# A change to a kernel

A Trainium2 kernel in raw Bass for eight cores. Each change is traced through the code before it is run; then its result is given, and at the end why.

## The inputs

From the reference program:

~~~python
kernel_name = 'mk_vit_tower_d1_tok_img2048_r4_9c4b92'
~~~

The reference program's inputs, by name, type and shape, before any split over the cores:

~~~text
x: float32 [16, 192, 64, 2]
L0_tok_log_dt: float32 [192]
L0_tok_B_ri: float32 [192, 64, 2]
L0_tok_inv_A_real: float32 [192, 64]
L0_tok_A_imag: float32 [192, 64]
L0_attn_qk_w: float32 [512, 512]
L0_attn_vg_w: float32 [1024, 512]
L0_attn_o_w: float32 [512, 512]
L0_attn_a_w: float32 [16, 512]
L0_attn_b_w: float32 [16, 512]
L0_attn_b_bias: float32 [16]
L0_attn_beta_bias: float32 [16]
L0_attn_A_log: float32 [16]
L0_attn_dt_bias: float32 [16]
L0_attn_q_conv_w: float32 [256, 1, 4]
L0_attn_k_conv_w: float32 [256, 1, 4]
L0_attn_v_conv_w: float32 [512, 1, 4]
L0_ffn_gate_up_packed: int32 [2816, 64]
L0_ffn_gate_up_scales: float16 [4, 2816]
L0_ffn_down_packed: int32 [512, 176]
L0_ffn_down_scales: float16 [11, 512]
~~~

## The kernel

This version passes the check below. Parts that the changes do not touch are left out, as marked.

~~~python
import math
from contextlib import ExitStack
import concourse.bass as bass
from concourse import mybir
F32 = mybir.dt.float32
F16 = mybir.dt.float16
F8 = mybir.dt.float8e4
I32 = mybir.dt.int32
ALU = mybir.AluOpType
ACT = mybir.ActivationFunctionType
X = mybir.AxisListType.X
CORES = 8
P = 128
B = 2
T = 192
C = 512
N = 64
H, DK, DV = 16, 16, 32
TC = P // B
NCH = T // TC
SUB = 16
NS = TC // SUB
HH, H8 = 2, 8
U = B * HH
KC = C // P
TAPS = 4
HIST = TAPS - 1
NM = 8
# ... lines 29 to 32 left out
NA, NB = 16, 32
HT = T // 2
TP = 16
PC = TC // (2 * TP)
# ... lines 37 to 39 left out
FROM_PSUM, ROOM_IN_PSUM = 4, 5
SAMPLES = U * NS
PAIR, COLS = 2 * SUB, 3 * 2 * SUB
# ... lines 43 to 49 left out
EPS_LN, EPS_L2, EPS_O, EPS_Y = 1e-5, 1e-6, float(2.0 ** -23), 1e-6
PZ = 2 * SUB + 4
FP8_SCALE = 64.0
# ... lines 53 to 63 left out
IN_BANK_6 = OUT_BANK.count(6)
RSQRT_FIRST = -(2.0 ** (-13 / 27))
RSQRT_BITS = 0x5EF9DF25 - (1 << 31)
# ... lines 67 to 73 stand in the diff
UNPACK_AFTER = {2: 0, 3: 1, 6: 5, 7: 6, 4: 3}
UP_HALF = UPW // 2
EARLY = (NS - 1) * H8
SPAN = EARLY + NS * H8
PAIRS = [(m, min(2, KF - m)) for m in range(0, KF, 2)]
def program(nc, ins, out):
    ctx = ExitStack()
    def sb(name, shape, dt=F32):
        return ctx.enter_context(nc.sbuf_tensor(name, shape, dt))
    def sem(name):
        return ctx.enter_context(nc.semaphore(name))
# ... lines 85 to 91 stand in the diff
        by_row = by_row.rearrange("p (z n) -> p z n", z=4)
        lower = lower.rearrange("p (k i j) -> p k i j", k=2, j=SUB)
        taps = taps.rearrange("p (m q) -> p m q", q=TAPS)
        shift = sb("shift", [P, 2], I32)
        decay_rate = sb("decay_rate", [P, 1])
# ... lines 97 to 107 left out
        htok, xn, xT = sb("htok", [P, NCH, C]), sb("xn", [P, C]), sb("xT", [P, KC, P])
        hsb, sq = sb("hsb", [P, C]), xn
# ... lines 110 to 112 left out
        gate = sb("gate", [P, KC, P])
        arena = sb("arena", [P, SAMPLES * COLS + SAMPLES * 2 * PAIR])
        tpk = arena[:, 0:SAMPLES * COLS].rearrange("p (n x) -> p n x", x=COLS)
        kksb = arena[:, SAMPLES * COLS:].rearrange("p (n x) -> p n x", x=2 * PAIR)
# ... lines 117 to 120 left out
        kkp, zp = sb("kkp", [P, SUB, PAIR]), sb("zp", [P, 4, SUB])
        inv, inv_t = sb("inv", [P, 2, SUB]), sb("inv_t", [P, 2, SUB])
        mask_q = sb("mask_q", [P, SUB, SUB])
        gw = sb("gw", [P, 12, SUB])
        gp = sb("gp", [P, 2, 2 * SUB])
# ... lines 126 to 128 left out
        zsb = am[0:2 * H, 0:P]
# ... lines 130 to 147 left out
                code_, scale_ = own[:, k * C:(k + 1) * C], own[:, 2 * C + k * C // 2:2 * C + (k + 1) * C // 2]
                nib = own[:, 3 * C:4 * C]
            return code_.bitcast(I32), scale_.bitcast(F16), nib.bitcast(I32), width
# ... lines 151 to 157 stand in the diff
        def sems(prefix, names):
            return [sem(prefix + n) for n in names.split()]
        const_in, weights_in, exp_in, set_in, x_in, dve_set, sin_in, sin_out = sems("", "const_in weights_in exp_in set_in x_in dve_set sin_in sin_out")
        code_in = [sem("code_in%d" % q) for q in range(len(TILES))]
        unpacked, dve_decoded, pool_decoded = (sem(n) for n in ("unpacked", "dve_decoded", "pool_decoded"))
# ... lines 163 to 171 stand in the diff
        o_sq, o_on, o_g, o_att, o_res = sems("o_", "sq on g att res")
        f_xn, f_xTp, f_xT, f_gu, f_sg, f_hid, f_y, f_sy, f_res, f_out = sems("f_", "xn xTp xT gu sg hid y sy res out")
        dve_done, pool_done, act_done = sem("dve_done"), sem("pool_done"), sem("act_done")
        N_CONST = 2
        def sp_order(made, fetch, load, evacuate, pairwise, invert, samplewise, down):
# ... lines 177 to 209 stand in the diff
            codes(0)
            rights(2)
            normalise(0)
            codes(5)
            rights(3)
# ... lines 215 to 221 stand in the diff
            normalise(1)
            masks(0)
            take(0, 1)
            invert(0)
            flip(0)
# ... lines 227 to 230 left out
            renew(0, 0)
            resid(0, 1)
            codes(7)
            renew(0, 1)
            resid(0, 2)
# ... lines 236 to 242 stand in the diff
            growth(1)
            attend(0)
            take(1, 1)
            spans(1)
            codes(3)
# ... lines 248 to 257 left out
            resid(1, 0)
            hidden(0, 5)
            codes(4)
            renew(1, 0)
            resid(1, 1)
# ... lines 263 to 269 stand in the diff
            resid(1, 3)
            renew(1, 3)
            output(1)
            gated(1)
            spans(2)
# ... lines 275 to 305 left out
        def pool_order(lefts, codes):
# ... lines 307 to 312 left out
            codes(1)
            codes(6)
            codes(2)
            lefts(5)
# ... lines 317 to 329 stand in the diff
            take(0, 0)
            gates(0)
            half(3)
            act_qk(0)
            sums(0)
# ... lines 335 to 344 stand in the diff
            half(4)
            opened(0)
            turn(1)
            solve(0)
            start(0, 0)
            start(0, 1)
            take(1, 0)
# ... lines 352 to 363 stand in the diff
            evacuate(1, 1)
            rotate(0)
            spans(1)
            sums(1)
# ... lines 368 to 379 left out
            take(2, 0)
            gates(2)
# ... lines 382 to 389 stand in the diff
            down(0)
            evacuate(2, 1)
            spans(2)
            sums(2)
# ... lines 394 to 510 left out
        def counted(order, names):
            before, passed = {}, dict.fromkeys(names, 0)
            def noting(name):
                def piece(*at_):
                    before[(name, *at_)] = dict(passed)
                    passed[name] += 1
# ... lines 517 to 525 stand in the diff
            if q < UP_PIECES:
                sides = lambda a: a.rearrange("p (a n) -> p a n", a=2)
                return [(sides(wgu[:, k, :])[:, :, q * UP_HALF:(q + 1) * UP_HALF], sides(value[:, k:4 * UPW:4]), sides(scale)) for k in range(KC)]
# ... lines 529 to 532 left out
        def decoded_before(engine, q):
            passed = DECODE[:DECODE.index(q) + 1]
            engine.wait_ge(dve_decoded, sum(DVE_TILES[p] for p in passed))
            engine.wait_ge(pool_decoded, sum(POOL_TILES[p] for p in passed))
# ... lines 537 to 543 left out
        def diagonals_read(engine, q):
            if q == 3:
# ... lines 546 to 555 stand in the diff
            if m < 4:
                return cv[:, m, :].rearrange("p (b t) -> p b t", b=B), lambda a: a
            there = by_sample(cv[:, 4:8, :].rearrange("p m r -> p (m r)"))[:, (m - 4) // 2, (m - 4) % 2]
            return there.rearrange("p (b s) i -> p b s i", b=B), lambda a: a.rearrange("p b (s i) -> p b s i", i=SUB)
# ... lines 560 to 564 left out
        def _(sp):
            sp.dma_start(exps, ins["exps"]).then_inc(exp_in, 16)
            sp.dma_start(xri, ins["x"]).then_inc(x_in, 16)
            sp.dma_start(consts[:], ins["consts"]).then_inc(const_in, 16)
            sp.dma_start(shift[:], ins["shift"]).then_inc(const_in, 16)
            for dst, name in ((wqkv, "wqkv"), (wg, "wg"), (wo, "wo")):
                sp.dma_start(dst[:], ins[name].rearrange("(k p) n -> p k n", p=P)).then_inc(weights_in, 16)
            sp.dma_start(wab[:], ins["wab"].rearrange("(k p) n -> p k n", p=P)).then_inc(weights_in, 16)
            def load_codes(q):
                k = q % 2
                words_, scale, _, _ = cut(q)
                if q in FREED_BY:
                    decoded_before(sp, FREED_BY[q])
                if q < UP_PIECES:
                    cols = slice(q * UPW, (q + 1) * UPW)
                    for half in range(2):
                        sp.dma_start(words_[half * N:(half + 1) * N], ins["gup"][:, cols]).then_inc(code_in[q], 16)
                        for g in range(KC):
                            at_ = half * N + g * 16
                            sp.dma_start(scale[at_:at_ + 16], ins["gus"][g:g + 1, cols].to_broadcast([16, UPW])).then_inc(code_in[q], 16)
                elif q == UP_PIECES:
                    sp.wait_ge(a_h, NCH * PC)
                    sp.dma_start(words_[:, 0:C], ins["dnp"][0:P, :]).then_inc(code_in[q], 16)
                    for g in range(8):
                        sp.dma_start(scale[g * 16:g * 16 + 16, 0:C], ins["dns"][g:g + 1, :].to_broadcast([16, C])).then_inc(code_in[q], 16)
                else:
                    y = q - UP_PIECES - 1
# ... lines 592 to 615 stand in the diff
            def samplewise(c):
                sp.wait_ge(p_out, 16 * (c + 1))
                if c >= 2:
                    sp.wait_ge(r_o, NS * (c - 1))
                src = pzd[c].rearrange("(n h) i x -> (h i) n x", h=H8)
                sp.dma_start(pzh[:, c % 2], src).then_inc(p_in, 16)
            def down(c):
                sp.wait_ge(f_res, c + 1)
# ... lines 624 to 631 stand in the diff
        def _(dve):
            count = [0]
            def go(i):
                count[0] += 1
                i.then_inc(dve_done, 1)
            def settle():
                dve.wait_ge(dve_done, count[0])
            def step(i):
                go(i)
                settle()
# ... lines 642 to 767 left out
            dve.tensor_tensor(first[:, 0], x1[:, 0], x2[:, 0], ALU.subtract).then_inc(a_first, 1)
            dve.scalar_tensor_tensor(first[:, 1], x1[:, 1], -1.0, x2[:, 1], ALU.mult, ALU.subtract).then_inc(a_first, 1)
# ... lines 770 to 776 stand in the diff
                right = rights_[:, i % 2]
                if i >= 2:
                    dve.wait_ge(a_h, i - 1)
                dve.wait_ge(a_neg, 1)
                table, spare = right_powers if i < FROM_PSUM else powers, room if i < ROOM_IN_PSUM else ee
# ... lines 782 to 793 left out
            def lefts(i):
# ... lines 795 to 809 left out
            def codes(q):
# ... lines 811 to 852 left out
            def triangle(a, size):
                each = a.rearrange("p (g x) -> p g x", x=17 * 2 * size)
# ... lines 855 to 861 stand in the diff
                    dve.wait_ge(b_tap, NM * (c - 1) + 4 * half + 4)
                ms = range(4 * half, 4 * half + 4)
                for q in range(1, TAPS if c else 0):
                    for m in ms:
                        there, like = conv_rows(m)
                        i = dve.scalar_tensor_tensor(there, like(cb[:, m, :, q:q + TC]), taps[:, m, q:q + 1], there, ALU.mult, ALU.add)
                        i.then_inc(b_conv, 1) if half == 0 and (q, m) == (TAPS - 1, ms[-1]) else go(i)
# ... lines 869 to 873 left out
                    mixed = cv[:, 4:8, :].rearrange("p m r -> p (m r)") if c else ps[:, 4, :]
                    dve.transpose(vt[:].rearrange("p n v -> p (n v)"), mixed).then_inc(b_vadd, 1)
# ... lines 876 to 895 stand in the diff
                for n in range(4):
                    a, b = gp[:, n % 2], gp[:, (n + 1) % 2]
                    step(dve.tensor_tensor(b[:, SUB:], a[:, SUB:], a[:, SUB - 2 ** n:2 * SUB - 2 ** n], ALU.add))
                total = gp[:, 0, SUB:]
                step(dve.tensor_tensor(dec[:], total.unsqueeze(1).to_broadcast(full), total.unsqueeze(2).to_broadcast(full), ALU.subtract))
                dve.tensor_scalar(dec[:], dec[:], 0.0, None, ALU.min).then_inc(p_dif, 1)
            def masks(c):
# ... lines 903 to 913 left out
                step(dve.tensor_tensor(dec[:], dec[:], lower[:, 0].rearrange("p i j -> p j i"), ALU.mult))
                dve.tensor_tensor(dec[:], dec[:], gw[:, 10, :].unsqueeze(1).to_broadcast(full), ALU.mult).then_inc(p_mask, 1)
            def flip(c):
# ... lines 917 to 923 stand in the diff
                step(dve.tensor_copy(tm[:, 16:256:34], am[:, 16:256:34]))
                (ta, tb, to), (_, _, ao) = triangle(tm[:], 2), triangle(am[:], 2)
                by_a, by_b = (a[:, :, 1:2, 0].to_broadcast([P, 4, 2]) for a in (ta, tb))
                turn = xm[:, 0:8].rearrange("p (g i) -> p g i", i=2)
# ... lines 928 to 952 left out
            def unit_parts(c, s):
                here = slice(s, SAMPLES, NS)
                grown = [pzh[:, c % 2, here, 2 * SUB + x:2 * SUB + x + 1].to_broadcast([P, U, DV]) for x in (1, 2, 3)]
                return (here, lambda a: a.rearrange("p (u v) -> p u v", u=U), *grown)
            def resid(c, s):
                n = NS * c + s
                here, by_unit, grown_k, _, decay = unit_parts(c, s)
# ... lines 960 to 963 left out
                dve.tensor_tensor(rr[:], carry[:, 0], vsb[:, c % 2, here, :], ALU.subtract).then_inc(r_r, 1)
                dve.wait_ge(r_s, n)
                step(dve.tensor_tensor(carry[:, 1], state[:], decay, ALU.mult))
            def renew(c, s):
                n = NS * c + s
                here, by_unit, _, grown_q, _ = unit_parts(c, s)
                dve.wait_ge(r_zk, n + 1)
                dve.tensor_tensor(state[:], carry[:, 1], by_unit(ps[:, 3, 0:P]), ALU.subtract).then_inc(r_s, 1)
                step(dve.tensor_tensor(carry[:, 2], by_unit(ps[:, 3, P:2 * P]), grown_q, ALU.mult))
                dve.wait_ge(o_on, c)
                dve.tensor_tensor(osb[:, here, :], carry[:, 2], by_unit(ps[:, 3, 2 * P:3 * P]), ALU.subtract).then_inc(r_o, 1)
            def output(c):
                total, root, spare = norms[:, 0], norms[:, 1], norms[:, 2]
                dve.wait_ge(o_sq, c + 1)
# ... lines 978 to 984 stand in the diff
                    rsqrt(root, total, spare)
                step(dve.tensor_tensor(osb[:], osb[:], root.unsqueeze(2).to_broadcast([P, SAMPLES, DV]), ALU.mult))
                dve.transpose(yy[:], osb[:].rearrange("p n v -> p (n v)")).then_inc(o_on, 1)
            def gated(c):
                dve.wait_ge(o_on, c + 1)
                dve.wait_ge(b_gate, c + 1)
# ... lines 991 to 993 left out
                for g in range(HH):
                    there, opened = (a[:, 2 * g:2 * g + 2, :].rearrange("p h (n i) -> p h n i", i=SUB) for a in (of, gate))
                    i = dve.tensor_tensor(there, by_sample(yy[:])[:, g], opened, ALU.mult)
                i.then_inc(o_g, 1)
            def attend(c):
                dve.wait_ge(o_att, c + 1)
                dve.tensor_tensor(htok[:, c, :], htok[:, c, :], ps[:, OUT_BANK[c], :], ALU.add).then_inc(o_res, 1)
# ... lines 1001 to 1008 left out
            def down(c):
                st = stat[:, c, 1]
                dve.wait_ge(f_sy, c + 1)
                if ("down", c) not in ROOT_ON_ACT:
# ... lines 1013 to 1019 stand in the diff
            def go(i):
                count[0] += 1
                i.then_inc(pool_done, 1)
            def settle():
                pool.wait_ge(pool_done, count[0])
            def step(i):
                go(i)
                settle()
            def lefts(i):
# ... lines 1029 to 1052 left out
            def codes(q):
# ... lines 1054 to 1061 left out
        def _(act):
# ... lines 1063 to 1065 left out
            def table(name):
                if loaded[0] != name:
                    act.preload_act_table_set(name)
                    loaded[0] = name
            def step(i):
                count[0] += 1
                i.then_inc(act_done, 1)
                act.wait_ge(act_done, count[0])
# ... lines 1074 to 1084 left out
            act.activation(powers[:, 3:13:3, :], powers[:, 4:14:3, :], ACT.Copy, scale=-1.0).then_inc(a_neg, 1)
            act.wait_ge(a_pow, 5)
            act.wait_ge(a_neg, 1)
            act.activation(right_powers, powers[:, 0:14, 0:FROM_PSUM * TP], ACT.Copy).then_inc(a_ps, 1)
            act.wait_ge(a_pow, 8)
            act.activation(powers[:, 16:26:3, :], powers[:, 15:25:3, :], ACT.Copy, scale=-1.0).then_inc(a_neg, 1)
            act.wait_ge(a_neg, 2)
            act.wait_ge(a_first, 2)
            act.activation(left_powers, powers[:, 14:26, DVE_LEFTS[0] * TP:(DVE_LEFTS[0] + 1) * TP], ACT.Copy).then_inc(a_ps, 1)
            act.wait_ge(const_in, 16 * N_CONST)
            def diagonals(half):
                for m in range(4 * half, 4 * half + 4):
                    for q in range(TAPS):
# ... lines 1098 to 1115 stand in the diff
                act.wait_ge(l_sum, n["act_qk"])
                act.wait_ge(f_xTp, n["attend"])
                act.wait_ge(f_sy, n["down"])
            def normalise(c):
# ... lines 1120 to 1122 left out
                act.wait_ge(n_scale, before_dve["normalise", c]["normalise"] + before_dve["normalise", c]["attend"] + 1)
                by_root(c, 0)
                rows_used("normalise", c)
                act.activation(xn[:], htok[:, c, :], ACT.Identity, scale=st[:, 9:10], bias=st[:, 11:12]).then_inc(b_xn, 1)
            def turn(c):
                act.wait_ge(b_xTp, c + 1)
                act.wait_ge(b_gp, c)
                act.wait_ge(b_qkv, 2 * c)
                act.wait_ge(b_ab, c)
                act.activation(xT[:].rearrange("p k r -> p (k r)"), ps[:, 4, :], ACT.Copy).then_inc(b_xT, 1)
            def taken(c, half):
                ms = slice(4 * half, 4 * half + 4)
                act.wait_ge(b_qkv, 2 * c + half + 1)
                act.activation(cb[:, ms, :, HIST:], ps[:, 5 - half, :].rearrange("p (m b t) -> p m b t", m=4, b=B), ACT.Copy).then_inc(b_cb, 1)
# ... lines 1137 to 1142 left out
            def take(c, half):
# ... lines 1144 to 1152 left out
            def act_qk(c):
# ... lines 1154 to 1160 left out
            def expand(c):
# ... lines 1162 to 1164 left out
                for which in (1, 0):
                    src = cv[:, 2 * which:2 * which + 2, :].rearrange("p g (n i) -> p g n i", i=SUB)
                    for h in range(2):
                        dst = kq[:, c % 2, :, which, h * SUB:(h + 1) * SUB].rearrange("p (g n) i -> p g n i", g=HH)
                        act.activation(dst, src, ACT.Copy, scale=pairs[:, h:h + 1]).then_inc(k_bd, 1)
            def solve(c):
                act.wait_ge(p_in, 16 * (c + 1))
                act.wait_ge(r_z, HH * c)
                for h in range(2):
                    dst = tpk[:, :, 0:2 * PAIR].rearrange("p n (z x) -> p n z x", z=2)[:, :, :, h * SUB:(h + 1) * SUB]
                    src = pzh[:, c % 2, :, 0:2 * SUB].rearrange("p n (z x) -> p n z x", z=2)
                    act.activation(dst, src, ACT.Copy, scale=pairs[:, h:h + 1]).then_inc(r_sol, 1)
            def sums(c):
# ... lines 1178 to 1181 left out
                inverse_root(inv[:], zp[:, 2:4, :], total, 1.0, eps[:, 1:2]).then_inc(l_in, 1)
            def gates(c):
                act.wait_ge(b_ab, c + 1)
# ... lines 1185 to 1193 stand in the diff
                if c >= 2:
                    act.wait_ge(r_r, NS * (c - 1))
                act.activation(vsb[:, c % 2], vt[:], ACT.Silu).then_inc(v_sb, 1)
            def opened(c):
                table(SILU_SET)
# ... lines 1199 to 1212 stand in the diff
                act.activation(dec[:], dec[:], ACT.Exp).then_inc(p_dec, 1)
# ... lines 1214 to 1220 stand in the diff
                for q in range(2):
                    i = act.activation(dst[:, :, q], src[:, :, q], ACT.Copy)
                i.then_inc(k_sb, 1)
            def start(c, g):
                if c >= 2:
                    act.wait_ge(r_zk, NS * (c - 1))
                act.wait_ge(r_z, HH * c + g + 1)
                act.activation(zz[:, c % 2, g * B * NS:(g + 1) * B * NS, :].rearrange("p n x -> p (n x)"), ps[:, 1 + g, :], ACT.Copy).then_inc(r_zp, 1)
            def output(c):
                act.wait_ge(r_o, NS * (c + 1))
                act.wait_ge(o_g, c)
# ... lines 1232 to 1238 stand in the diff
                if ("attend", c) in ROOT_ON_ACT:
                    table(EXP_SET)
                act.wait_ge(n_scale, before_dve["attend", c]["normalise"] + before_dve["attend", c]["attend"] + 1)
# ... lines 1242 to 1244 left out
                act.activation(xn[:].rearrange("p (k s w) -> p k s w", k=KC, s=2), src, ACT.Identity, scale=st[:, 9:10], bias=st[:, 11:12]).then_inc(f_xn, 1)
            def rotate(c):
                act.wait_ge(f_xTp, c + 1)
                act.wait_ge(f_gu, len(PAIRS) * c)
                act.activation(x2T[:].rearrange("p k r -> p (k r)"), ps[:, OUT_BANK[c], :], ACT.Copy).then_inc(f_xT, 1)
            def hidden(c, j):
# ... lines 1251 to 1256 left out
                act.activation(sg[:, n % 2, 0:w * P], ps[:, 4 + n % 2, 0:w * P], ACT.Silu, scale=FP8_SCALE).then_inc(f_sg, 1)
            def down(c):
# ... lines 1259 to 1262 left out
                rows_used("down", c)
                squares = act.activation(xn[:], ps[:, 6, :], ACT.Square, accum_out=st[:, 12:13])
                if ("down", c) in ROOT_ON_ACT:
# ... lines 1266 to 1272 stand in the diff
            pe.wait_ge(dve_set, 1)
            def emptied_4(*piece):
                n = before_pe[piece]
                pe.wait_ge(b_xT, n["normalise"])
                pe.wait_ge(b_cb, n["project"] // 2 * 2)
                pe.wait_ge(b_vadd, n["conv"] // 2)
                if n["hidden"]:
                    pe.wait_ge(f_hid, (n["hidden"] + 1) // 2 * 2 - 1)
            def emptied_5(*piece):
                n = before_pe[piece]
                pe.wait_ge(l_in, n["sums"])
                pe.wait_ge(b_silu, min(n["conv"], 1))
                if n["project"]:
                    pe.wait_ge(b_cb, (n["project"] + 1) // 2 * 2 - 1)
                pe.wait_ge(f_hid, n["hidden"] // 2 * 2)
# ... lines 1288 to 1294 stand in the diff
                pe.wait_ge(f_res, n["down"])
            def emptied_for_attend(*piece):
# ... lines 1297 to 1299 left out
                else:
                    n = before_pe[piece]
                    pe.wait_ge(a_hsb, 2 * NCH)
                    pe.wait_ge(o_res, n["attend"])
                    pe.wait_ge(f_xT, n["rotate"])
# ... lines 1305 to 1312 left out
            def tok(i):
# ... lines 1314 to 1321 left out
                for t in range(TP):
                    g, q = t % 4, i % PC * (TP // 4) + t // 4
                    for r in range(2):
                        for h in range(2):
                            part = slice(h * N, (h + 1) * N)
                            dst = ps[32 * g:32 * g + 32, 7 * h, 2 * P + q * NB:2 * P + (q + 1) * NB]
                            x = pe.matmul(dst, lefts_[part, i % 2, r, t, :], rights_[part, i % 2, r, t, :], start=(r == 0), stop=(r == 1))
                x.then_inc(a_h, 1)
            def normalise(c):
# ... lines 1331 to 1341 left out
            def conv(half):
# ... lines 1343 to 1345 left out
                for m in range(4 * half, 4 * half + 4):
                    if half:
                        dst = by_sample(ps[:, 4, :])[:, m // 2 % 2, m % 2].rearrange("p (b s) i -> p b s i", b=B)
                    else:
                        dst = ps[:, 5, m * P:(m + 1) * P].rearrange("p (b s i) -> p b s i", b=B, i=SUB)
# ... lines 1351 to 1353 left out
            def ab(c):
# ... lines 1355 to 1358 left out
            def spread(c):
# ... lines 1360 to 1367 left out
            def opened(c):
# ... lines 1369 to 1374 left out
            def sums(c):
# ... lines 1376 to 1383 left out
            def gram(c):
# ... lines 1385 to 1432 left out
            def attend(c):
# ... lines 1434 to 1436 left out
            def rotate(c):
# ... lines 1438 to 1460 left out
            def down(c):
# ... lines 1462 to 1466 left out
def kernel(**inputs):
# ... lines 1468 to 1478 left out
        return np.concatenate(sides, axis=2).reshape(-1, FG)
    def by_side(a):
        return np.moveaxis(a.reshape(*a.shape[:-1], NCH, 2, HT // NCH), -2, 0).reshape(2, *a.shape[:-1], HT)
    def by_pair(a):
        return np.tile(a.reshape(HH, 1, 1, H8), (1, B, NS, 1)).reshape(P, 1)
# ... lines 1484 to 1494 left out
    consts = {
        "ident": np.eye(P), "pairs": p[:, None] // SUB % 2 == np.arange(2)[None, :],
        "by_head": EARLY + p[:, None] // DK == np.arange(SPAN)[None, :],
        "by_row": np.concatenate([(p[:, None] // H8 == z) & (EARLY + p[:, None] % H8 == np.arange(SPAN)[None, :]) for z in range(4)], axis=1),
# ... lines 1499 to 1505 stand in the diff
    each = [{"x": np.ascontiguousarray(np.moveaxis(by_side(x[c * B:(c + 1) * B].transpose(2, 3, 0, 1)), -2, -1).reshape(P, 2, HT, B))} for c in range(CORES)]
    shapes = {**host, **each[0]}
    aps = {k: nc.dram_tensor("in_" + k, v.shape, mybir.dt.from_np(v.dtype), kind="ExternalInput").ap() for k, v in shapes.items()}
    o = nc.dram_tensor("out_0", (B, T, C), F32, kind="ExternalOutput").ap()
# ... lines 1510 to 1513 left out
~~~

## The check

Each version is built for the chip and then run in the instruction-level simulator with its race detector on. The run must end, and the outputs must be finite and agree with the reference within bounds. A version can fail by a data race, a semaphore race, a deadlock, NaN or inf, wrong values, a read of memory that it has not written, or a refusal by the build. The simulator fills memory that was never written with NaN and refuses most reads of bytes that still belong to an earlier tile.

## Change 1, to the kernel above

~~~diff
--- before.py
+++ after.py
@@ -67,7 +67,7 @@
 CODE_LOADS = [10] * UP_PIECES + [9] + [2] * (KF - DOWN_TILES)
 WARM = 4
 SILU_SET, EXP_SET, SIN_SET = "silu_and_others", "natural_log_exp_and_others", "trig_and_small"
-ROOT_ON_ACT = {("normalise", 0), ("attend", NCH - 1), ("output", NCH - 1), ("down", NCH - 1)}
+ROOT_ON_ACT = {("normalise", 0), ("normalise", 1), ("normalise", 2), ("attend", NCH - 1), ("output", NCH - 1), ("down", NCH - 1)}
 WORK_LAST = 7
 DECODE = (0, 5, 1, 6, 2, 7, 3, 4)
 FREED_BY = {2: 0, 3: 1, 7: 5}
@@ -85,7 +85,7 @@
     def dram(name, shape):
         return nc.dram_tensor(name, shape, F32, kind="Internal").ap()
     with ctx:
-        names = {"ident": P, "pairs": 2, "by_head": SPAN, "by_row": 4 * SPAN, "lower": 2 * SUB * SUB, "taps": NM * TAPS, "pair_bias": 3, "eps": 4}
+        names = {"ident": P, "pairs": 2, "by_head": SPAN, "by_row": 4 * SPAN, "lower": 2 * SUB * SUB, "taps": NM * TAPS, "pair_bias": 3, "eps": 5}
         consts = sb("consts", [P, sum(names.values())])
         ident, pairs, by_head, by_row, lower, taps, pair_bias, eps = (
             consts[:, a - w:a] for a, w in ((sum(list(names.values())[:n + 1]), w) for n, w in enumerate(names.values())))
@@ -151,7 +151,7 @@
         ps = ctx.enter_context(nc.psum_tensor("ps", [P, 8, 512], F32))
         right_powers = ps[:, 1:3, :].rearrange("p z x -> p (z x)")[:, 0:14 * FROM_PSUM * TP].rearrange("p (k t) -> p k t", k=14)
         left_powers, room = ps[:, 4, 0:12 * TP].rearrange("p (k t) -> p k t", k=12), ps[:, 3, :]
-        hd = dram("h_scratch", (NCH, TC, NA, B, NB))
+        hd = dram("h_scratch", (NCH, B, TC, NA, NB))
         kkd = dram("kk_scratch", (NCH, SAMPLES, H8 // 2, SUB, 2, PAIR))
         pzd = dram("pz_scratch", (NCH, P, SUB, PZ))
         block = ctx.enter_context(nc.Block())
@@ -163,9 +163,10 @@
         a_pow, a_neg, a_first, a_right, a_left, a_turn, a_ps, a_h, a_hsb, a_hout, a_hin = sems("a_", "pow neg first right left turn ps h hsb hout hin")
         n_scale, o_sum, o_root = (sem(n) for n in ("n_scale", "o_sum", "o_root"))
         b_xn, b_xTp, b_xT, b_qkv, b_cb, b_tap, b_conv, b_silu, b_hist, b_vadd, b_vhist, b_diag, b_mixed = sems("b_", "xn xTp xT qkv cb tap conv silu hist vadd vhist diag mixed")
-        b_ab, b_zsb, b_zp, b_zin, b_gp, b_gate = sems("b_", "ab zsb zp zin gp gate")
+        b_ab, b_zsb, b_zp, b_gp, b_gate = sems("b_", "ab zsb zp gp gate")
         l_sq, l_sum, l_in = sems("l_", "sq sum in")
-        k_bd, k_gram, k_sb, k_out, k_in, k_t = sems("k_", "bd gram sb out in t")
+        k_bd, k_gram, k_sb, k_in, k_t = sems("k_", "bd gram sb in t")
+        k_out = [sem("k_out%d" % g) for g in range(HH)]
         v_sb = sem("v_sb")
         p_z, p_e, p_one, p_ln, p_dif, p_dec, p_mask, p_pz, p_out, p_in = sems("p_", "z e one ln dif dec mask pz out in")
         r_sol, r_key, r_z, r_zp, r_ks, r_r, r_zk, r_s, r_o = sems("r_", "sol key z zp ks r zk s o")
@@ -177,33 +178,40 @@
             load(0)
             load(5)
             load(1)
-            made(0)
+            made(0, 0)
+            made(0, 1)
             fetch(0)
             load(6)
             load(2)
             made(1)
             fetch(1)
-            evacuate(0)
-            pairwise(0)
+            evacuate(0, 0)
+            evacuate(0, 1)
+            pairwise(0, 0)
+            pairwise(0, 1)
             invert(0)
             samplewise(0)
             load(7)
             made(2)
             load(3)
-            evacuate(1)
-            pairwise(1)
+            evacuate(1, 0)
+            evacuate(1, 1)
+            pairwise(1, 0)
+            pairwise(1, 1)
             load(4)
             fetch(2)
             invert(1)
             samplewise(1)
-            evacuate(2)
-            pairwise(2)
+            evacuate(2, 0)
+            evacuate(2, 1)
+            pairwise(2, 0)
+            pairwise(2, 1)
             invert(2)
             down(0)
             samplewise(2)
             down(1)
             down(2)
-        def dve_order(rights, lefts, codes, normalise, take, decays, growth, spans, masks, flip, invert, start, resid, renew, output, gated, attend, hidden, down):
+        def dve_order(rights, lefts, codes, normalise, take, growth, spans, masks, flip, invert, start, resid, renew, output, gated, attend, hidden, down):
             rights(0)
             rights(1)
             lefts(1)
@@ -215,7 +223,6 @@
             codes(1)
             codes(6)
             rights(4)
-            decays(0)
             growth(0)
             take(0, 0)
             spans(0)
@@ -236,7 +243,6 @@
             renew(0, 2)
             resid(0, 3)
             renew(0, 3)
-            decays(1)
             output(0)
             gated(0)
             take(1, 0)
@@ -263,7 +269,6 @@
             take(2, 0)
             renew(1, 1)
             resid(1, 2)
-            decays(2)
             growth(2)
             take(2, 1)
             renew(1, 2)
@@ -317,13 +322,12 @@
             codes(7)
             codes(3)
             codes(4)
-        def act_order(diagonals, half, made, fetch, normalise, turn, take, act_qk, expand, solve, sums, gates, spread, act_v, opened, decays, growth, spans, evacuate, start, output, attend, rotate, hidden, down):
+        def act_order(diagonals, half, made, normalise, turn, take, act_qk, expand, solve, sums, gates, spread, act_v, opened, spans, evacuate, start, output, attend, rotate, hidden, down):
             diagonals(0)
             diagonals(1)
             half(0)
             half(1)
-            made(0)
-            fetch(0)
+            made(0, 1)
             normalise(0)
             turn(0)
             half(2)
@@ -335,10 +339,8 @@
             expand(0)
             spread(0)
             evacuate(0, 0)
-            decays(0)
             evacuate(0, 1)
             take(0, 1)
-            growth(0)
             spans(0)
             act_v(0)
             normalise(1)
@@ -352,12 +354,10 @@
             gates(1)
             spread(1)
             output(0)
-            decays(1)
             take(1, 1)
             half(5)
             act_qk(1)
             expand(1)
-            growth(1)
             opened(1)
             attend(0)
             evacuate(1, 0)
@@ -382,8 +382,6 @@
             take(2, 1)
             spread(2)
             act_qk(2)
-            decays(2)
-            growth(2)
             expand(2)
             output(1)
             evacuate(2, 0)
@@ -517,9 +515,11 @@
                 return piece
             order(*(noting(name) for name in names))
             return before
-        before_dve = counted(dve_order, ("rights", "lefts", "codes", "normalise", "take", "decays", "growth", "spans", "masks", "flip", "invert", "start", "resid", "renew", "output", "gated", "attend", "hidden", "down"))
-        before_act = counted(act_order, ("diagonals", "half", "made", "fetch", "normalise", "turn", "take", "act_qk", "expand", "solve", "sums", "gates", "spread", "act_v", "opened", "decays", "growth", "spans", "evacuate", "start", "output", "attend", "rotate", "hidden", "down"))
+        before_dve = counted(dve_order, ("rights", "lefts", "codes", "normalise", "take", "growth", "spans", "masks", "flip", "invert", "start", "resid", "renew", "output", "gated", "attend", "hidden", "down"))
+        before_act = counted(act_order, ("diagonals", "half", "made", "normalise", "turn", "take", "act_qk", "expand", "solve", "sums", "gates", "spread", "act_v", "opened", "spans", "evacuate", "start", "output", "attend", "rotate", "hidden", "down"))
         before_pe = counted(pe_order, ("tok", "normalise", "project", "conv", "ab", "spread", "opened", "sums", "gram", "start", "keys", "parts", "attend", "rotate", "hidden", "down_first", "down", "warm"))
+        def rooted(what, c):
+            return sum((what, k) in ROOT_ON_ACT for k in range(c + 1))
         def coded(q):
             value = cut(q)[2].bitcast(F8)
             scale = cut(q)[1]
@@ -546,10 +546,15 @@
                 engine.wait_ge(b_conv, 1)
             if q == 2:
                 engine.wait_ge(b_mixed, 1)
-        def token_rows(g):
-            return hsb[32 * g:32 * g + NA * B, :].rearrange("p (q l) -> p q l", l=NB)
-        def token_major(c, b):
-            return htok[b * TC:(b + 1) * TC, c, :].rearrange("t (a l) -> t a l", l=NB)
+        def token_rows(g, b):
+            return hsb[32 * g + b:32 * g + NA * B:B, :].rearrange("p (q l) -> p q l", l=NB)
+        MADE = [PC * 4 * B, 4 * B, 4 * B]
+        def moved_out(c):
+            return 16 * sum(MADE[:c])
+        def send(queue, c, g, part):
+            qs = slice(part * (TP // 4), (part + 1) * (TP // 4)) if part is not None else slice(0, PC * TP // 4)
+            for b in range(B):
+                queue.dma_start(hd[c, b, g::4].rearrange("q a l -> a q l")[:, qs], token_rows(g, b)[:, qs]).then_inc(a_hout, 16)
         units = [(g, b) for g in range(HH) for b in range(B)]
         quads = [slice(PAIR * k, PAIR * (k + 1)) for k in range(P // PAIR)]
         def conv_rows(m):
@@ -592,24 +597,25 @@
                     rest = ins["dnp"][P + 16 * y:P + 16 * y + 16, :]
                     sp.dma_start(words_[:, 0:C], rest.unsqueeze(1).to_broadcast([16, 8, C])).then_inc(code_in[q], 16)
                     sp.dma_start(scale[:, 0:C], ins["dns"][8 + y:9 + y, :].to_broadcast([P, C])).then_inc(code_in[q], 16)
-            def made(c):
-                sp.wait_ge(a_hsb, 2 * c + 2)
-                for g in range(4 if c else 2):
-                    sp.dma_start(hd[c, g::4].rearrange("q a b l -> (a b) q l"), token_rows(g)).then_inc(a_hout, 16)
+            def made(c, part=None):
+                sp.wait_ge(a_hsb, 2 * c + (2 if part is None else part + 1))
+                for g in range(2 if part == 1 else 4):
+                    send(sp, c, g, part)
             def fetch(c):
-                sp.wait_ge(a_hout, 16 * 4 * (c + 1))
-                for b in range(B if c else 1):
-                    sp.dma_start(token_major(c, b), hd[c, :, :, b, :]).then_inc(a_hin, 16)
-            def evacuate(c):
-                sp.wait_ge(k_sb, HH * (c + 1))
+                sp.wait_ge(a_hout, moved_out(c + 1))
+                sp.dma_start(htok[:, c, :], hd[c].rearrange("b t a l -> (b t) (a l)")).then_inc(a_hin, 16)
+            def evacuate(c, g):
+                sp.wait_ge(k_sb, HH * c + g + 1)
+                here = slice(g * B * NS, (g + 1) * B * NS)
                 for k, rows_ in enumerate(quads):
-                    dst = kkd[c, :, k].rearrange("n j h x -> j n (h x)")
-                    sp.dma_start(dst, kksb[rows_.start:rows_.start + SUB]).then_inc(k_out, 16)
-            def pairwise(c):
-                sp.wait_ge(k_out, 64 * (c + 1))
+                    dst = kkd[c, here, k].rearrange("n j h x -> j n (h x)")
+                    sp.dma_start(dst, kksb[rows_.start:rows_.start + SUB, here]).then_inc(k_out[g], 16)
+            def pairwise(c, g):
+                sp.wait_ge(k_out[g], 64 * (c + 1))
                 sp.wait_ge(p_pz, c)
+                here = slice(g * B * NS, (g + 1) * B * NS)
                 for h in range(2):
-                    sp.dma_start(kkp[h::2], kkd[c, :, :, :, h].rearrange("n k j x -> (n k) j x")).then_inc(k_in, 16)
+                    sp.dma_start(kkp[g * P // 2 + h:(g + 1) * P // 2:2], kkd[c, here, :, :, h].rearrange("n k j x -> (n k) j x")).then_inc(k_in, 16)
             def invert(c):
                 sp.wait_ge(p_pz, c + 1)
                 sp.dma_start(pzd[c], pz[:]).then_inc(p_out, 16)
@@ -624,8 +630,9 @@
                 for b in range(B):
                     sp.dma_start(out[b, c * TC:(c + 1) * TC, :], htok[b * TC:(b + 1) * TC, c, :]).then_inc(f_out, 16)
             sp_order(made, fetch, load_codes, evacuate, pairwise, invert, samplewise, down)
-            sp.wait_ge(a_hout, 16 * 4 * NCH)
-            sp.wait_ge(k_out, 64 * NCH)
+            sp.wait_ge(a_hout, moved_out(NCH))
+            for sent in k_out:
+                sp.wait_ge(sent, 64 * NCH)
             sp.wait_ge(p_out, 16 * NCH)
             sp.wait_ge(f_out, 32 * NCH)
         @block.vector
@@ -770,7 +777,7 @@
             dve.wait_ge(const_in, 16 * N_CONST)
             settle()
             dve.wait_ge(a_first, 2)
-            dve.tensor_tensor(pair_bias[:, 1:2], pair_bias[:, 1:2], pair_bias[:, 2:3], ALU.add).then_inc(dve_set, 1)
+            dve.scalar_tensor_tensor(pair_bias[:, 1:2], pair_bias[:, 1:2], -1.0, pair_bias[:, 2:3], ALU.mult, ALU.subtract).then_inc(dve_set, 1)
             dve.wait_ge(dve_set, 1)
             def rights(i):
                 cols = slice(i * TP, (i + 1) * TP)
@@ -855,7 +862,7 @@
                 at_ = [0, 17 * size, 16 * size]
                 return [each[:, :, o:o + 16 * size].rearrange("p g (r q) -> p g r q", q=16)[:, :, :, 0:size] for o in at_]
             def normalise(c):
-                dve.wait_ge(a_hin, 16 * B * (c + 1))
+                dve.wait_ge(a_hin, 16 * (c + 1))
                 norm(c, 0, htok[:, c, :])
             def take(c, half):
                 if c:
@@ -876,20 +883,15 @@
                 dve.wait_ge(b_vadd if half else b_conv, c + 1)
                 dve.tensor_copy(cb[:, ms[0]:ms[-1] + 1, :, 0:HIST], cb[:, ms[0]:ms[-1] + 1, :, TC:TC + HIST]).then_inc(b_vhist if half else b_hist, 1)
             full = [P, SUB, SUB]
-            def decays(c):
-                dve.wait_ge(b_zin, c + 1)
-                dve.wait_ge(p_pz, c)
-                step(dve.tensor_tensor(gw[:, 0:2, :], zp[:, 0:2, :], pair_bias[:, 0:2].unsqueeze(2).to_broadcast([P, 2, SUB]), ALU.add))
-                go(dve.scalar_tensor_tensor(gw[:, 2, :], gw[:, 0, :], -1.0, gw[:, 0, :], ALU.mult, ALU.min))
-                dve.tensor_scalar(gw[:, 3, :], gw[:, 1, :], -1.0, None, ALU.mult).then_inc(p_z, 1)
             def growth(c):
                 dve.wait_ge(p_e, c + 1)
-                dve.tensor_scalar(gw[:, 4:6, :], gw[:, 4:6, :], 1.0, None, ALU.add).then_inc(p_one, 1)
+                step(dve.tensor_scalar(gw[:, 11, :], gw[:, 5, :], 1.0, None, ALU.add))
+                step(dve.reciprocal(gw[:, 6, :], gw[:, 11, :]))
+                go(dve.tensor_scalar(gw[:, 10, :], gw[:, 6, :], -2.0, None, ALU.mult))
+                dve.tensor_scalar(gw[:, 6, :], gw[:, 6, :], 2.0, None, ALU.mult).then_inc(p_one, 1)
                 dve.wait_ge(p_one, c + 1)
-                step(dve.reciprocal(gw[:, 6, :], gw[:, 5, :]))
-                go(dve.tensor_scalar(gw[:, 10, :], gw[:, 6, :], -2.0, None, ALU.mult))
-                step(dve.tensor_scalar(gw[:, 6, :], gw[:, 6, :], 2.0, None, ALU.mult))
             def spans(c):
+                dve.wait_ge(p_z, c + 1)
                 dve.wait_ge(p_ln, c + 1)
                 step(dve.scalar_tensor_tensor(gw[:, 8, :], gw[:, 0, :], 0.0, gw[:, 7, :], ALU.max, ALU.add))
                 step(dve.tensor_scalar(gp[:, 0, SUB:], gw[:, 8, :], decay_rate[:, 0:1], None, ALU.mult))
@@ -917,7 +919,7 @@
                 dve.wait_ge(k_bd, 4 * c + 2)
                 dve.transpose(kt[:], kq[:, c % 2, :, 1, :]).then_inc(k_t, 1)
             def invert(c):
-                dve.wait_ge(k_in, 32 * (c + 1))
+                dve.wait_ge(k_in, 64 * (c + 1))
                 dve.wait_ge(p_mask, c + 1)
                 step(dve.tensor_tensor(am[:, 0:256].rearrange("p (i j) -> p i j", j=SUB), kkp[:, :, SUB:], dec[:].rearrange("p j i -> p i j"), ALU.mult))
                 go(dve.tensor_tensor(pz[:, :, SUB:2 * SUB], kkp[:, :, 0:SUB], mask_q[:], ALU.mult))
@@ -978,7 +980,7 @@
                 summed = dve.tensor_reduce(total, yy[:].rearrange("p (n v) -> p n v", v=DV), X, ALU.add)
                 if ("output", c) in ROOT_ON_ACT:
                     summed.then_inc(o_sum, 1)
-                    dve.wait_ge(o_root, 1)
+                    dve.wait_ge(o_root, rooted("output", c))
                 else:
                     step(summed)
                     step(dve.tensor_scalar(total, total, 1.0 / DV, EPS_O, ALU.mult, ALU.add))
@@ -1013,7 +1015,7 @@
                     step(dve.tensor_scalar(st[:, 12:13], st[:, 12:13], 1.0 / C, EPS_Y / FP8_SCALE ** 4, ALU.mult, ALU.add))
                     rsqrt(st[:, 13:14], st[:, 12:13], st[:, 14:15], True)
                 dve.scalar_tensor_tensor(htok[:, c, :], ps[:, 6, :], st[:, 13:14], htok[:, c, :], ALU.mult, ALU.add).then_inc(f_res, 1)
-            dve_order(rights, lefts, codes, normalise, take, decays, growth, spans, masks, flip, invert, start, resid, renew, output, gated, attend, hidden, down)
+            dve_order(rights, lefts, codes, normalise, take, growth, spans, masks, flip, invert, start, resid, renew, output, gated, attend, hidden, down)
         @block.gpsimd
         def _(pool):
             count = [0]
@@ -1098,18 +1100,15 @@
                         act.activation(diagonal(m, q), ident, ACT.Copy, scale=taps[:, m, q:q + 1]).then_inc(b_diag, 1)
             def half(i):
                 act.wait_ge(a_h, i + 1)
-                act.wait_ge(a_hout, 16 * 4 * (i // PC))
+                act.wait_ge(a_hout, moved_out(i // PC))
                 part = slice(i % PC * P, (i % PC + 1) * P)
                 for h in range(2):
                     move = act.activation(hsb[:, 2 * P * h:2 * P * (h + 1)][:, part], ps[:, 7 * h, 2 * P:][:, part], ACT.Copy)
                 move.then_inc(a_hsb, 1)
-            def made(c):
-                act.wait_ge(a_hsb, 2 * c + 2)
+            def made(c, part):
+                act.wait_ge(a_hsb, 2 * c + part + 1)
                 for g in range(2, 4):
-                    act.dma_start(hd[c, g::4].rearrange("q a b l -> (a b) q l"), token_rows(g)).then_inc(a_hout, 16)
-            def fetch(c):
-                act.wait_ge(a_hout, 16 * 4 * (c + 1))
-                act.dma_start(token_major(c, 1), hd[c, :, :, 1, :]).then_inc(a_hin, 16)
+                    send(act, c, g, part)
             def rows_used(*piece):
                 n = before_act[piece]
                 act.wait_ge(b_xTp, n["normalise"])
@@ -1185,9 +1184,17 @@
                 act.wait_ge(p_pz, c)
                 act.activation(zsb, ps[0:2 * H, 6, 0:P], ACT.Copy).then_inc(b_zsb, 1)
             def spread(c):
+                table(EXP_SET)
                 act.wait_ge(b_zp, c + 1)
-                act.wait_ge(p_z, c)
-                act.activation(zp[:, 0:2, :], ps[:, 6, P:P + 2 * SUB].rearrange("p (z i) -> p z i", z=2), ACT.Copy).then_inc(b_zin, 1)
+                act.wait_ge(dve_set, 1)
+                act.wait_ge(p_dif, c)
+                act.wait_ge(p_one, c)
+                rate, beta = (ps[:, 6, P + k * SUB:P + (k + 1) * SUB] for k in range(2))
+                step(act.activation(gw[:, 2, :], rate, ACT.Abs, bias=pair_bias[:, 0:1]))
+                act.activation(gw[:, 0, :], rate, ACT.Identity, bias=pair_bias[:, 0:1]).then_inc(p_z, 1)
+                step(act.activation(gw[:, 4, :], gw[:, 2, :], ACT.Exp, scale=-1.0))
+                act.activation(gw[:, 5, :], beta, ACT.Exp, scale=-1.0, bias=pair_bias[:, 1:2]).then_inc(p_e, 1)
+                act.activation(gw[:, 7, :], gw[:, 4, :], ACT.Ln, bias=eps[:, 4:5]).then_inc(p_ln, 1)
             def act_v(c):
                 table(SILU_SET)
                 act.wait_ge(b_vadd, c + 1)
@@ -1199,14 +1206,6 @@
                 act.wait_ge(b_gp, c + 1)
                 act.wait_ge(o_g, c)
                 act.activation(gate[:].rearrange("p m r -> p (m r)"), ps[:, 6, :], ACT.Silu).then_inc(b_gate, 1)
-            def decays(c):
-                table(EXP_SET)
-                act.wait_ge(p_z, c + 1)
-                act.activation(gw[:, 4:6, :], gw[:, 2:4, :], ACT.Exp).then_inc(p_e, 1)
-            def growth(c):
-                table(EXP_SET)
-                act.wait_ge(p_one, c + 1)
-                act.activation(gw[:, 7, :], gw[:, 4, :], ACT.Ln).then_inc(p_ln, 1)
             def spans(c):
                 table(EXP_SET)
                 act.wait_ge(p_dif, c + 1)
@@ -1214,7 +1213,7 @@
                 act.wait_ge(p_mask, c)
                 act.activation(gw[:, 9, :], gp[:, 0, SUB:], ACT.Exp).then_inc(p_dec, 1)
             def evacuate(c, g):
-                act.wait_ge(k_out, 64 * c)
+                act.wait_ge(k_out[g], 64 * c)
                 act.wait_ge(k_gram, HH * c + g + 1)
                 dst = kksb[:, g * B * NS:(g + 1) * B * NS, :].rearrange("p n (h q i) -> p n q h i", h=2, q=2)
                 src = ps[:, 1 + g, :].rearrange("p (n q h i) -> p n q h i", q=2, h=2, i=SUB)
@@ -1232,7 +1231,7 @@
                 act.activation(yy[:], osb[:].rearrange("p n v -> p (n v)"), ACT.Square).then_inc(o_sq, 1)
                 if ("output", c) in ROOT_ON_ACT:
                     table(EXP_SET)
-                    act.wait_ge(o_sum, 1)
+                    act.wait_ge(o_sum, rooted("output", c))
                     inverse_root(norms[:, 1], norms[:, 2], norms[:, 0], 1.0 / DV, eps[:, 2:3]).then_inc(o_root, 1)
             def attend(c):
                 st = stat[:, c, 1]
@@ -1266,7 +1265,7 @@
                     step(squares)
                     squares = inverse_root(st[:, 13:14], st[:, 14:15], st[:, 12:13], 1.0 / C, eps[:, 3:4])
                 squares.then_inc(f_sy, 1)
-            act_order(diagonals, half, made, fetch, normalise, turn, take, act_qk, expand, solve, sums, gates, spread, act_v, opened, decays, growth, spans, evacuate, start, output, attend, rotate, hidden, down)
+            act_order(diagonals, half, made, normalise, turn, take, act_qk, expand, solve, sums, gates, spread, act_v, opened, spans, evacuate, start, output, attend, rotate, hidden, down)
         @block.tensor
         def _(pe):
             pe.wait_ge(const_in, 16 * N_CONST)
@@ -1288,7 +1287,7 @@
             def emptied_6(*piece):
                 n = before_pe[piece]
                 pe.wait_ge(b_zsb, n["ab"])
-                pe.wait_ge(b_zin, n["spread"])
+                pe.wait_ge(p_e, n["spread"])
                 pe.wait_ge(b_gate, n["opened"])
                 pe.wait_ge(o_res, min(n["attend"], IN_BANK_6))
                 pe.wait_ge(f_xT, min(n["rotate"], IN_BANK_6))
@@ -1499,7 +1498,7 @@
         "lower": np.tile(np.concatenate([(i[:, None] > i[None, :]).ravel(), (i[:, None] <= i[None, :]).ravel()]), (P, 1)),
     }
     conv = np.concatenate([g["attn_q_conv_w"], g["attn_k_conv_w"], g["attn_v_conv_w"][lanes]]).reshape(NM, P, TAPS).transpose(1, 0, 2).reshape(P, NM * TAPS)
-    late = [conv, by_pair(g["attn_dt_bias"]), by_pair(g["attn_b_bias"]), by_pair(g["attn_beta_bias"]), np.tile(np.array([EPS_LN, EPS_L2, EPS_O, EPS_Y / FP8_SCALE ** 4]), (P, 1))]
+    late = [conv, by_pair(g["attn_dt_bias"]), by_pair(g["attn_b_bias"]), by_pair(g["attn_beta_bias"]), np.tile(np.array([EPS_LN, EPS_L2, EPS_O, EPS_Y / FP8_SCALE ** 4, 1.0]), (P, 1))]
     host["consts"] = np.concatenate([a.astype(np.float32) for a in [*consts.values(), *late]], axis=1)
     host["shift"] = np.stack([np.where(p < N, 4, 0), 28 - 4 * (p % 8)], axis=1).astype(np.int32)
     host = {k: np.ascontiguousarray(v) for k, v in host.items()}
~~~

### Trace

1. The hunks in order.
- `ROOT_ON_ACT` gains normalise 1 and 2, and `eps` is widened to 5 columns.
- `hd` becomes (NCH, B, TC, NA, NB). `b_zin` goes and `k_out` becomes two semaphores.
- SP order: `made(0, 0)`, `made(0, 1)`, and `evacuate` and `pairwise` per group.
- DVE and ACT orders drop `decays`. ACT also drops `growth` and `fetch`, and `made` becomes `made(0, 1)`.
- New helpers: `rooted`, `token_rows(g, b)`, `MADE`, `moved_out`, `send`.
- SP bodies of `made`, `fetch`, `evacuate`, `pairwise` and the final waits change.
- DVE: `pair_bias` column 1 is negated; `normalise`, `growth`, `spans`, `invert`, `output` change.
- ACT: `half`, `made`, `spread`, `evacuate`, `output` change. PE: bank 6 waits on `p_e`. Host: `eps` gains 1.0.

2. Roots. `rooted("output", c)` counts the members up to c. Only ("output", 2) exists, so both waits use 1, as before. For normalise, the body of `by_root` and the lines after `def normalise(c):` are left out. The printed part still waits on `n_scale` before the activation. No printed line decides further.

3. `eps`. `names` has 5 columns, and the host array `[EPS_LN, ..., EPS_Y / FP8_SCALE ** 4, 1.0]` has 5. `eps` is last in both, so earlier columns do not move. `eps[:, 4:5]` is 1.0, loaded under `const_in`. This closes.

4. Counts on `a_hout`. PC = 64 // 32 = 2 and TP = 16. `MADE` is [16, 8, 8]. Chunk 0: SP part 0 sends 4 groups × 2 batches = 8, SP part 1 sends 2 × 2 = 4, and ACT part 1 sends groups 2 and 3, which is 4; total 16. Chunk 1: SP with part None sends 8. Chunk 2: 8. `moved_out` gives 256, 384, 512. Increments of chunk 1 need `a_hsb` at 4, and `half(2)` first waits for `moved_out(1)` = 256, so no later increment can fill an earlier wait. The counts close.

5. Does a part 0 send race with `half(1)`? `half(0)` writes `hsb` columns 0:128 and 256:384; `half(1)` writes 128:256 and 384:512. Part 0 reads `qs` = slice(0, 4), columns 0:128. These are disjoint, so there is no race. That raises another question: which send reads columns 256:384?

6. Coverage of `token_rows`. `hsb` is [P, 512] and `NB` = 32, so `rearrange("p (q l) -> p q l", l=NB)` gives q = 0..15. On the DRAM side, `hd[c, b, g::4]` selects 64 / 4 = 16 tokens, also q = 0..15. The slices are:
- part 0: slice(0, 4), q = 0..3;
- part 1: slice(4, 8), q = 4..7;
- None: `slice(0, PC * TP // 4)` = slice(0, 8), q = 0..7.
No call ever reaches q = 8..15.

7. Are q = 8..15 real tokens or padding? PE `tok` writes bank `7 * h` at columns `2 * P + q * NB` with q = 0..7, for h = 0 and h = 1. `half` copies side h to `hsb[:, 2 * P * h:2 * P * (h + 1)]`, so side 1 occupies columns 256..511, which is q = 8..15. The host's `by_side` reshapes to `(NCH, 2, HT // NCH)` = (3, 2, 32): each 64-token chunk has two sides of 32 tokens. With token = 4q + g, side 0 is tokens 0..31 and side 1 is tokens 32..63. The old send moved all 16 q with `"q a b l -> (a b) q l"` and no slice. The side 1 tokens are real and are now left behind.

8. Who else writes `hd`? `send` is the only printed writer, called only from the two `made` bodies. `fetch(0)` runs once `a_hout` reaches 256, which it does, and reads `hd[c].rearrange("b t a l -> (b t) (a l)")`, all 64 tokens of both batches. Tokens 32..63 of each batch were never written. `hd` is `kind="Internal"`, with no input to fill it. The rows landing in `htok` partitions 32..63 and 96..127 therefore come from unwritten DRAM. Timing does not alter this, and chunks 1 and 2 repeat it.

9. Grams per group. `evacuate(c, g)` sends 4 quads, 64 on `k_out[g]`, and `pairwise` waits 64 × (c + 1) on the same one. Each `kkd[c, here, :, :, h]` read has 8 × 4 = 32 rows, and `kkp[64g + h:64(g + 1):2]` has 32 partitions. `k_in` gets 4 × 16 = 64, as `invert` expects. ACT reuses each `kksb` half after `k_out[g]` reaches 64c. This closes.

10. Decay path. ACT computes |x|, x, exp(-|x|), exp(-(y + bias)) and ln(1 + ·). The DVE bias is -(a) - (b), the right sign, and `dve_set` is waited on. `growth` forms 2 / (1 + e), as before. `gw[:, 5]` is freed by `p_one`, and `gw[:, 0]` and `gw[:, 7]` by `p_dif`. `spans` waits on `p_z` and `p_ln`.

11. Bank 6 after `spread`. PE waits on `p_e`, carried by the last activation that reads the bank. The Trainium skill's PSUM page states that ScalarE's queue is strict FIFO, and the Abs was waited on. The Identity read is not waited on separately, but it precedes two later activations in that queue. The suspicion is weak beside step 8.

12. Deadlock before the fetch? SP `load(0)`, `load(5)` and `load(1)` have no `FREED_BY` entry. `made(0, 0)` needs `a_hsb` 1 and `made(0, 1)` needs 2, both from ACT halves that wait on `moved_out(0)` = 0. ACT then issues its sends. `fetch(0)` is reached.

13. Weighing. Counts, group splits and the decay algebra close. The certain fault is the slice in `send`: half of every chunk's tokens stay in `hsb`, and `fetch(0)` reads DRAM that nothing wrote. It comes early on every schedule. The same bytes hold the simulator's NaN fill, so the report could name NaN instead, but the first event is the unwritten read. The forecast is a failure by reading memory never written.

Verdict before the run: it reads memory that it has not written, or goes out of bounds (chance of passing: 5 in 100).

### Result

The version produced NaN or inf.

~~~text
NonfiniteError: h_scratch has 32768 nan elements, 50%
~~~

## Trying a fix

Steps 6 to 8 found it: `send` never reaches q = 8..15. `h_scratch` is `hd`; `fetch(0)` reads 2 × 64 × 16 × 32 = 65536 elements, and the unsent tokens 32..63 of both batches are the 32768 NaN elements, 50%.

~~~diff
--- before.py
+++ after.py
@@ -549,11 +549,13 @@
         def token_rows(g, b):
             return hsb[32 * g + b:32 * g + NA * B:B, :].rearrange("p (q l) -> p q l", l=NB)
-        MADE = [PC * 4 * B, 4 * B, 4 * B]
+        MADE = [2 * PC * 4 * B, 4 * B, 4 * B]
         def moved_out(c):
             return 16 * sum(MADE[:c])
         def send(queue, c, g, part):
-            qs = slice(part * (TP // 4), (part + 1) * (TP // 4)) if part is not None else slice(0, PC * TP // 4)
+            w = TP // 4
+            cuts = [slice(0, 2 * PC * w)] if part is None else [slice((PC * side + part) * w, (PC * side + part + 1) * w) for side in range(2)]
             for b in range(B):
-                queue.dma_start(hd[c, b, g::4].rearrange("q a l -> a q l")[:, qs], token_rows(g, b)[:, qs]).then_inc(a_hout, 16)
+                for qs in cuts:
+                    queue.dma_start(hd[c, b, g::4].rearrange("q a l -> a q l")[:, qs], token_rows(g, b)[:, qs]).then_inc(a_hout, 16)
         units = [(g, b) for g in range(HH) for b in range(B)]
         quads = [slice(PAIR * k, PAIR * (k + 1)) for k in range(P // PAIR)]
~~~

Part 0 now sends q 0..3 and 8..11, exactly what `half(0)` fills; part 1 sends 4..7 and 12..15; None sends all 16. Chunk 0 makes 32 transfers, so `moved_out` gives 512, 640 and 768, matching every wait. Access patterns keep their rank. The remaining risk is a hidden second fault in the decay path, such as use of `gw` row 11 in left-out lines or the separate read before `p_e`. Chance of passing: 80 in 100.

The patched version passed the check.

The run confirms that the split sends, with all sixteen q covered, pass the check; the patched version was not run on a chip. The patch cures the fault and keeps the early part 0 sends, which may still overlap `half(1)`. It gives up nothing of the change but adds 16 transfers for chunk 0. The forecast's doubt about `gw` row 11 rested on left-out lines, and its two risks did not show in this run.

## Why change 1 failed

The deciding rule comes from the code: every token fetched must have been sent, and a full count on `a_hout` shows only that the issued transfers landed. Before the change each send moved all 16 q without a slice, so both sides reached `hd`. The NaN fill comes from the check's description. By the code, a chip would be harmed too (not run): half the token rows would be whatever the scratch held.

The trace in hindsight. The cause was reached, but the kind of failure was misjudged. Steps 6 to 8 decided it, and they hold. Step 13 is false in its forecast of the kind, "a failure by reading memory never written": the check reported NaN elements. The fetch does read bytes that nothing wrote, but the report named the NaN fill found there. The step had named that NaN report as possible and set it aside. The other counts recompute for the failing version: 256, 384 and 512 on `a_hout`, 64 on `k_in`. Step 2 left `by_root` open because its lines are left out. Step 11's weak doubt about the bank 6 reads applies to the patched version too; its pass shows only that the simulator accepts them.

To carry over. When a copy through DRAM scratch is split into slices, list the index values each call covers against the full extent of the axis, including a second side at higher columns. Matching semaphore counts do not show that all the data moved.
